# A change to a kernel

A Trainium2 kernel in raw Bass. Each change is traced through the code before it is run; then its result is given, and at the end why.

## The kernel

This version passes the check below. Parts that the changes do not touch are left out, as marked.

~~~python
from collections import namedtuple
from contextlib import ExitStack
import concourse.bass as bass
from concourse import mybir
ALU = mybir.AluOpType
ACT = mybir.ActivationFunctionType
AX = mybir.AxisListType
F32 = mybir.dt.float32
F16 = mybir.dt.float16
BF16 = mybir.dt.bfloat16
I32 = mybir.dt.int32
RMAX = bass.bass_isa.ReduceOp.max
ds = bass.ds
P = 128
BANK = 512
T = 125
WN = 5
WT = T // WN
ROW = 32
WROWS = 8
HALF = WROWS * ROW // P
WPAD = WT + 1
GROUPS = ((0, 7), (7, 6), (13, 7), (20, 6))
GCOLS = 7 * HALF
PARTS = ((0, 13), (13, WT - 13))
CE = 36
SE = 4
NSUB = CE // SE
RING = 3
SPLIT = 4
CHUNK = 4
MAGIC = 12582912.0
PAD_NODE = 4000
HSCALE = 1024.0
TOP = 28000.0
EPS = 1e-5
def record(**fields):
    return namedtuple("Record", list(fields))(**fields)
class Chain:
    def __init__(self, engine, sem):
        self.engine, self.sem, self.base, self.n = engine, sem, 0, 0
    def link(self, instruction):
        self.n += 1
        instruction.then_inc(self.sem, 1)
        self.engine.wait_ge(self.sem, self.base + self.n)
    def turn(self, base):
        self.base, self.n = base, 0
def shapes_of(N, E, D, H, K):
    G = N // T
    NW = N // WN
    RPP = -(-(-(-E // ROW) + WROWS) // P)
    NCH = -(-G // CHUNK)
    s = record(
        N=N, E=E, D=D, H=H, K=K, G=G,
        NW=NW,
        NB=NW // T,
        TB=T // WT,
        M=WN * G,
        RPP=RPP, EPP=RPP * ROW,
        NCH=NCH, chunks=[(n * CHUNK, min(CHUNK, G - n * CHUNK)) for n in range(NCH)],
        RAW=3 * D + 2 * D + 1,
        HW=2 * D + 1)
# ... lines 63 to 65 left out
def place(nc, s, ctx):
    N, G, D, K = s.N, s.G, s.D, s.K
    tensors = {}
    start = (nc.sbuf_base + 63) // 64 * 64
    top = nc.sbuf_usable_end
    size = {F32: 4, I32: 4, F16: 2, BF16: 2}
    def put(at, end, name, rows, cols, dt):
        nbytes = (cols * size[dt] + 31) // 32 * 32
        assert at + nbytes <= end, (name, at + nbytes, end)
        tensors[name] = nc.alloc_sbuf_tensor_at(name, [rows, cols], dt, offset=at)
        return at + nbytes
    def run(at, end, rows):
        for name, r, cols, dt in rows:
            at = put(at, end, name, r, cols, dt)
        return at
    common = run(start, top, [
        ("ident16", P, P, F16), ("identf", P, P, F32), ("ones16", P, P, F16), ("onesf", P, P, F32),
        ("starts", 1, G, I32), ("flag", 1, 2, I32), ("epst", P, 1, F32)])
    digits = run(common, top, [
        ("mT", P, G * HALF * WPAD, F16), ("lT", P, G * HALF * WPAD, F16), ("rel", P, G * CE, F16),
        ("hs", T, G * s.HW, F16), ("iotaR", P, T * GCOLS, F16)])
    n0 = GCOLS
    c_at = run(digits, top, [
        ("om0", P, T * n0, F16), ("om1", P, T * n0, F16), ("ol0", P, T * n0, F16), ("ol1", P, T * n0, F16),
        ("oe0", P, T * SE, BF16), ("oe1", P, T * SE, BF16), ("oe2", P, T * SE, BF16),
        ("fx0", P, 3 * SE * D, F32), ("fx1", P, 3 * SE * D, F32), ("fx2", P, 3 * SE * D, F32),
        ("bt", T, G * T, F16), ("stage", T, s.RAW, F32),
        ("geni", P, 2, I32), ("gen", P, 4, F32), ("genr", P, G, F32), ("zeros", P, 3 * D, F16)])
    assert G * T <= 2 * T * n0
    tensors["osrc"] = nc.alloc_sbuf_tensor_at("osrc", [P, G * T], F16, offset=digits)
    run(c_at, top, [("C", T, G * N, F16)])
    W = WROWS * ROW
    run(digits, top, [
        ("srci", P, s.EPP, I32), ("dsti", P, s.EPP, I32), ("keyf", P, s.EPP, F32),
        ("rowmax", P, s.RPP, F32), ("wfirst", P, s.NW, F32), ("before", P, s.RPP * s.NW, F16),
        ("iota8", P, WROWS, F32), ("rowidx", P, s.NB * WROWS, I32), ("wkey0", P, s.NB, F32),
        ("kw", P, s.NB * W, F32), ("md", P, s.NB * W, F32), ("lod", P, s.NB * W, F32),
        ("m16", P, s.NB * W, F16), ("l16", P, s.NB * W, F16), ("val", P, s.NB * W, F32),
        ("dk", P, G * CE, I32), ("tfirst", P, G, F32), ("relf", P, G * CE, F32), ("vale", P, G * CE, F32),
        ("cnt", P, 2, F32), ("startf", 1, G, F32), ("flagf", 1, 4, F32),
        ("xa", T, G * D, F32), ("xca", T, G * D, F32), ("sqa", T, G * D, F32), ("sta", T, 4 * G, F32)])
    kept = run(common, c_at, [
        ("dinv", T, G, F32), ("growth", T, 1, F32), ("omega", T, 3 * K, F32),
        ("hN", T, G * D, F32), ("Vt", D + 1, 3 * K * D, F32)])
    vecs = run(kept, c_at, [
        ("hc", T, G * D, F32), ("W1t", D, s.H, F32), ("W2t", s.H, D, F32), ("vec", P, 6, F32), ("mv", P, 8, F32),
        ("stats", P, s.NCH * 6, F32), ("ep1", T, 2, F32), ("stc", T, 4 * G, F32), ("tmp", T, s.TB * D, F32)])
    zed = run(vecs, c_at, [("hT", D, N, F32)])
    run(zed, c_at, [("z1", P, N, F32)])
    run(zed, c_at, [("raw0", T, s.TB * s.RAW, F32), ("raw1", T, s.TB * s.RAW, F32)])
    run(vecs, c_at, [("degrow", 1, N, F32)])
    run(vecs, c_at, [("xcc", T, G * D, F32), ("sqc", T, G * D, F32), ("vabs", D, 3 * K * D, F32)])
    run(kept, c_at, [
        ("vs0", T, G * 2 * D, F16), ("vs1", T, G * 2 * D, F16), ("bB", T, G * D, F32), ("hTc", D + 1, N, F32),
# ... lines 120 to 122 left out
    def dram(name, shape):
        return nc.dram_tensor(name, shape, F32, kind="Internal").ap()
    return record(
        ps=ctx.enter_context(nc.psum_tensor("ps", [P, 8 * BANK], F32)),
        key_dram=dram("key_dram", [P * s.RPP, ROW]), h_dram=dram("h_dram", [T, G * D]),
        raw_dram=dram("raw_dram", [G * T, s.RAW]), res_dram=dram("res_dram", [T, G * D]), **tensors)
def tiles3(ap, inner):
    return ap.rearrange("p (i c) -> p i c", c=inner)
def wide(ap, n):
    return ap.unsqueeze(2).broadcast_to([ap.shape[0], ap.shape[1], n])
def layernorm(nc, dve, chain, s, xs, xc, sq, st, out, variance_ready, std_ready):
    G, D = s.G, s.D
# ... lines 135 to 139 left out
    chain.link(nc.vector.tensor_tensor(sq[:, :], xc[:, :], xc[:, :], ALU.mult))
    nc.vector.tensor_reduce(var, sq3, AX.X, ALU.add).then_inc(variance_ready, 1)
    dve.wait_ge(std_ready, 1)
    chain.link(nc.vector.reciprocal(rstd, st[:, 2 * G:3 * G]))
    chain.link(nc.vector.tensor_tensor(xc3, xc3, wide(rstd, D), ALU.mult))
    chain.link(nc.vector.tensor_scalar(out[:, :], xc[:, :], 0.0, None, ALU.max))
def layernorm_root(nc, act, s, b, st, variance_ready, std_ready):
    G = s.G
    act.wait_ge(variance_ready, 1)
    nc.scalar.activation(st[:, 2 * G:3 * G], st[:, G:2 * G], ACT.Sqrt, bias=b.epst[0:T, :],
                         scale=1.0 / s.D).then_inc(std_ready, 1)
def keys_phase(nc, s, b, A, sem):
    N, G, D, E, NB, NW, RPP, EPP = s.N, s.G, s.D, s.E, s.NB, s.NW, s.RPP, s.EPP
    W = WROWS * ROW
    full, rest = E // EPP, E % EPP
# ... lines 155 to 162 left out
    dve_own, pool_own = sem("dve_own_a"), sem("pool_own_a")
    ps = b.ps
    with nc.Block() as block:
        @block.sync
        def _(sp):
            sp.dma_start(tiles3(b.xa[:, :], D), A.x.rearrange("(i p) c -> p i c", p=T)).then_inc(x_in, 16)
            sp.wait_ge(pads_set, 2)
            loads = 0
# ... lines 171 to 182 left out
            with sp.Fori(0, G) as i:
                first = sp.value_load(b.starts[0:1, ds(i, 1)], min_val=0, max_val=E - P * CE)
                sp.dma_start(b.dk[:, ds(i * CE, CE)],
                             A.dst[ds(first, P * CE)].rearrange("(p c) -> p c", p=P)).then_inc(targets_in, 16)
            sp.wait_ge(targets_in, 16 * G)
            sp.wait_ge(h_stored, 16)
            sp.wait_ge(key_stored, 16)
        @block.gpsimd
        def _(pool):
# ... lines 192 to 210 left out
            nc.gpsimd.memset(b.lT[:, :], -1.0).then_inc(ident_made, 1)
            nc.gpsimd.memset(tiles3(b.hs[:, :], s.HW)[:, :, 2 * D:], 1.0).then_inc(ident_made, 1)
            nc.gpsimd.memset(b.cnt[:, :], 0.0).then_inc(ident_made, 1)
            nc.gpsimd.memset(b.flagf[:, :], 0.0).then_inc(ident_made, 1)
# ... lines 215 to 224 left out
        def _(pe):
# ... lines 226 to 246 left out
            nc.tensor.matmul(ps[0:1, 0:2], b.onesf[:, 0:1], b.cnt[:, :], start=True,
                             stop=True).then_inc(count_summed, 1)
        @block.scalar
        def _(act):
            act.wait_ge(ident_made, 1)
            layernorm_root(nc, act, s, b, b.sta, var_a, std_a)
        @block.vector
        def _(dve):
            chain = Chain(dve, dve_own)
            link = chain.link
            dve.wait_ge(edges_in, 16 * 2 * (bool(full) + bool(rest)))
            nc.vector.scalar_tensor_tensor(b.keyf[:, :], b.dsti[:, :], float(N), b.srci[:, :], ALU.mult,
                                           ALU.add).then_inc(key_made, 1)
            link(nc.vector.tensor_reduce(b.rowmax[:, :], tiles3(b.dsti[:, :], ROW), AX.X, ALU.max))
            dve.wait_ge(iotas_made, 5)
# ... lines 262 to 265 left out
            for j in range(NB):
                nc.vector.tensor_scalar(b.rowidx[0:T, j * WROWS:(j + 1) * WROWS], b.iota8[0:T, :],
                                        ps[0:T, j:j + 1], None, ALU.add).then_inc(rows_made, 1)
            nc.vector.tensor_scalar(b.starts[0:1, :], ps[0:1, BANK:BANK + G], float(ROW), float(E - P * CE),
                                    ALU.mult, ALU.min).then_inc(starts_made, 1)
            dve.wait_ge(x_in, 16)
            layernorm(nc, dve, chain, s, b.xa, b.xca, b.sqa, b.sta, b.xca, var_a, std_a)
# ... lines 273 to 288 left out
            link(nc.vector.scalar_tensor_tensor(lod, md, -float(T), kw, ALU.mult, ALU.add))
            nc.vector.tensor_scalar(b.l16[0:T, :], lod, -1.0, float(P), ALU.max, ALU.min).then_inc(digits_made, 1)
            nc.vector.tensor_scalar(b.m16[0:T, :], md, -1.0, float(P), ALU.max, ALU.min).then_inc(digits_made, 1)
            link(nc.vector.tensor_scalar(val, md, s.M - 0.5, None, ALU.is_le))
            nc.vector.scalar_tensor_tensor(kw, md, -0.5, val, ALU.is_ge, ALU.mult,
                                           accum_out=b.cnt[0:T, 0:1]).then_inc(counted, 1)
            dve.wait_ge(targets_in, 16 * G)
            link(nc.vector.tensor_tensor(tiles3(b.relf[:, :], CE), tiles3(b.dk[:, :], CE), wide(b.tfirst[:, :], CE),
                                         ALU.subtract))
            link(nc.vector.tensor_scalar(b.vale[:, :], b.relf[:, :], T - 0.5, None, ALU.is_le))
            link(nc.vector.tensor_scalar(b.rel[:, :], b.relf[:, :], -1.0, float(P), ALU.max, ALU.min))
            nc.vector.scalar_tensor_tensor(b.relf[:, :], b.relf[:, :], -0.5, b.vale[:, :], ALU.is_ge, ALU.mult,
                                           accum_out=b.cnt[:, 1:2]).then_inc(counted, 1)
            for t, turn in enumerate((b.mT, b.lT)):
                dve.wait_ge(turned, t + 1)
                view = turn[:, :].rearrange("p (i w h) -> p i w h", h=HALF, w=WPAD)
                for j in range(NB):
                    for h in range(HALF):
                        at = (2 + 3 * t) * BANK + (j * HALF + h) * P
                        link(nc.vector.tensor_copy(view[:, j * s.TB:(j + 1) * s.TB, 0:WT, h],
                                                   tiles3(ps[:, at:at + T], WT)))
            dve.wait_ge(count_summed, 1)
            link(nc.vector.tensor_scalar(b.flagf[:, 0:2], ps[0:1, 0:2], float(E), None, ALU.is_equal))
            link(nc.vector.tensor_tensor(b.flag[:, 0:1], b.flagf[:, 0:1], b.flagf[:, 1:2], ALU.mult))
def finish_tile(nc, s, b, pe, i, q):
    G, D = s.G, s.D
    pe.wait_ge(q.bt_made, 2 * i + 3)
    for k in range(G):
        last = nc.tensor.matmul(b.ps[0:T, 7 * BANK + 3 * D:7 * BANK + s.RAW], b.bt[:, k * T:(k + 1) * T],
                                b.hs[:, k * s.HW:(k + 1) * s.HW], start=(k == 0), stop=(k == G - 1))
    last.then_inc(q.sums_made, 1)
    for n, (k0, kn) in enumerate(s.chunks):
        before = n - 3 if n >= 3 else max(c for c in range(s.NCH) if c % 3 == n) - s.NCH
        pe.wait_ge(q.c_stored, i * s.NCH + (before + 1 + 3))
        for k in range(k0, k0 + kn):
            at = (4 + n % 3) * BANK + (k - k0) * T
            last = nc.tensor.matmul(b.ps[0:T, at:at + T], b.bt[:, k * T:(k + 1) * T], b.ident16[0:T, 0:T],
                                    start=True, stop=True)
        last.then_inc(q.c_turned, 1)
def start_counts(act, q):
    act.sem_inc(q.c_stored, 3)
    act.sem_inc(q.bt_made, 1)
    act.sem_inc(q.staged, 1)
    act.sem_inc(q.c_turned, 1)
    act.sem_inc(q.raw_stored, 16)
def store_tile(nc, s, b, act, i, q, C3):
    act.wait_ge(q.sums_made, i + 1)
    act.wait_ge(q.raw_stored, 16 * i + 16)
    nc.scalar.activation(b.stage[:, :], b.ps[0:T, 7 * BANK:7 * BANK + s.RAW], ACT.Copy).then_inc(q.staged, 1)
    for n, (k0, kn) in enumerate(s.chunks):
        act.wait_ge(q.c_turned, i * s.NCH + n + 2)
        at = (4 + n % 3) * BANK
        nc.scalar.activation(b.C[:, ds(i * s.N + k0 * T, kn * T)], b.ps[0:T, at:at + kn * T],
                             ACT.Copy).then_inc(q.c_stored, 1)
    act.wait_ge(q.staged, i + 2)
    act.dma_start(b.raw_dram[ds(i * T, T), :], b.stage[:, :]).then_inc(q.raw_stored, 16)
def feature_parts(nc, pool, chain, fx, n):
    fx3 = fx[:, :].rearrange("p (t c) -> p t c", t=3)
    hi = fx[:, :].bitcast(BF16).rearrange("p (t c two) -> p t c two", t=3, two=2)
    chain.link(nc.gpsimd.tensor_tensor(fx3[:, 1, 0:n], fx3[:, 0, 0:n], hi[:, 0, 0:n, 1], ALU.subtract))
    return nc.gpsimd.tensor_tensor(fx3[:, 2, 0:n], fx3[:, 1, 0:n], hi[:, 1, 0:n, 1], ALU.subtract)
def feature_view(fx, slot_edges, e, D):
    return fx[:, :].bitcast(BF16).rearrange("p (t j c two) -> p t j c two", t=3, j=slot_edges, two=2)[:, :, e, :, 1]
def counts_sems(sem, tag):
    names = ("groups_made", "groups_used", "zeros_set", "waited", "bt_made", "sums_made", "c_turned", "c_stored", "staged",
             "raw_stored", "feats_in0", "feats_in1", "feats_in2", "feats_split", "hots_made", "sub_used", "act_own", "dve_own", "pool_own")
    return record(**{n: sem(n + tag) for n in names})
def sorted_counts(nc, s, b, A, q):
    N, G, D, E, M = s.N, s.G, s.D, s.E, s.M
    fx, oe = (b.fx0, b.fx1, b.fx2), (b.oe0, b.oe1, b.oe2)
    om, ol = (b.om0, b.om1), (b.ol0, b.ol1)
    feats_in = (q.feats_in0, q.feats_in1, q.feats_in2)
    def sync(sp):
        with sp.Fori(0, G) as i:
            first = sp.value_load(b.starts[0:1, ds(i, 1)], min_val=0, max_val=E - P * CE)
            feats = A.edge_attr[ds(first, P * CE), :].rearrange("(p c) d -> p c d", p=P)
            for k in range(NSUB):
                sp.wait_ge(q.sub_used, i * NSUB + k + 1)
                sp.dma_start(fx[k % RING][:, 0:SE * D].rearrange("p (c d) -> p c d", d=D),
                             feats[:, k * SE:(k + 1) * SE, :]).then_inc(feats_in[k % RING], 16)
    def gpsimd(pool):
        chain = Chain(pool, q.pool_own)
        with pool.Fori(0, G) as i:
            chain.turn(i * NSUB)
            for k in range(NSUB):
                pool.wait_ge(feats_in[k % RING], 16 * (i * (NSUB // RING) + k // RING + 1))
                feature_parts(nc, pool, chain, fx[k % RING], SE * D).then_inc(q.feats_split, 1)
    def vector(dve):
        iota3 = tiles3(b.iotaR[:, :], GCOLS)
        def group(i, g):
            w0, wn = GROUPS[g][0], GROUPS[g][1] * HALF
            at = i * (HALF * WPAD) + w0 * HALF
            dve.wait_ge(q.groups_used, i * 4 + g + 1)
            for digit, hot, rows in ((b.mT, om, M), (b.lT, ol, T)):
                last = nc.vector.tensor_tensor(
                    tiles3(hot[g % 2][:, 0:rows * wn], wn),
                    digit[:, ds(at, wn)].unsqueeze(1).broadcast_to([P, rows, wn]),
                    iota3[:, 0:rows, 0:wn], ALU.is_equal)
            last.then_inc(q.groups_made, 1)
        def sub(i, k):
            dve.wait_ge(q.sub_used, i * NSUB + k + 1)
            nc.vector.tensor_tensor(
                tiles3(oe[k % RING][:, :], SE),
                b.rel[:, ds(i * CE + k * SE, SE)].unsqueeze(1).broadcast_to([P, T, SE]),
                iota3[:, 0:T, 0:SE], ALU.is_equal).then_inc(q.hots_made, 1)
        with dve.Fori(0, G) as i:
            group(i, 0)
            group(i, 1)
            for k in range(SPLIT):
                sub(i, k)
            group(i, 2)
            group(i, 3)
            for k in range(SPLIT, NSUB):
                sub(i, k)
    def tensor(pe):
        pe.sem_inc(q.groups_used, 2)
        pe.sem_inc(q.sub_used, RING)
        def part(i, p):
            if p:
                pe.wait_ge(q.bt_made, i * 2 + 2)
            else:
                pe.wait_ge(q.bt_made, i * 2 + 1)
            for g in (2 * p, 2 * p + 1):
                pe.wait_ge(q.groups_made, i * 4 + g + 1)
                w0, wn = GROUPS[g]
                cols = wn * HALF
                o_m, o_l = tiles3(om[g % 2][:, 0:M * cols], cols), tiles3(ol[g % 2][:, 0:T * cols], cols)
                for w in range(min(wn, WT - w0)):
                    at = (w0 - PARTS[p][0] + w) * P
                    for h in range(HALF):
                        last = nc.tensor.matmul(b.ps[0:T, at:at + M], o_l[:, :, w * HALF + h],
                                                o_m[:, :, w * HALF + h], start=(h == 0), stop=(h == HALF - 1))
                last.then_inc(q.groups_used, 1)
        def sub(i, k):
            if k == 0:
                pe.wait_ge(q.staged, i + 1)
            pe.wait_ge(q.hots_made, i * NSUB + k + 1)
            pe.wait_ge(q.feats_split, i * NSUB + k + 1)
            hot = tiles3(oe[k % RING][:, :], SE)
            for e in range(SE):
                n = k * SE + e
                last = nc.tensor.matmul(
                    b.ps[0:T, 7 * BANK:7 * BANK + 3 * D].rearrange("p (t c) -> p t c", t=3), hot[:, :, e],
                    feature_view(fx[k % RING], SE, e, D), start=(n == 0), stop=(n == CE - 1))
            last.then_inc(q.sub_used, 1)
        with pe.Fori(0, G) as i:
            part(i, 0)
            for k in range(SPLIT):
                sub(i, k)
            part(i, 1)
            for k in range(SPLIT, NSUB):
                sub(i, k)
            finish_tile(nc, s, b, pe, i, q)
    def scalar(act):
        start_counts(act, q)
        with act.Fori(0, G) as i:
            act.wait_ge(q.c_turned, i * s.NCH + 1)
            for p in range(2):
                act.wait_ge(q.groups_used, 2 + i * 4 + 2 * p + 2)
                w0, real = PARTS[p]
                counts = b.ps[0:T, 0:real * P].rearrange("p (w m) -> p w m", m=P)[:, :, 0:M]
                counts = counts.rearrange("p w (d k) -> p w d k", k=G)
                to = b.bt[:, :].rearrange("p (k w d) -> p w d k", d=WN, w=WT)[:, w0:w0 + real]
                nc.scalar.activation(to, counts, ACT.Copy).then_inc(q.bt_made, 1)
            store_tile(nc, s, b, act, i, q, None)
        act.wait_ge(q.raw_stored, 16 * G + 16)
    return record(sync=sync, gpsimd=gpsimd, vector=vector, tensor=tensor, scalar=scalar)
def counts_phase(nc, s, b, A, sem):
    fast = sorted_counts(nc, s, b, A, counts_sems(sem, "_sorted"))
    slow = general_counts(nc, s, b, A, counts_sems(sem, "_any"))
    def either(engine, one, other):
        covered = engine.value_load(b.flag[0:1, 0:1], min_val=0, max_val=1)
        with engine.If(covered == 1):
            one(engine)
        with engine.Else():
            other(engine)
    with nc.Block() as block:
        @block.sync
        def _(sp):
            either(sp, fast.sync, slow.sync)
        @block.gpsimd
        def _(pool):
            either(pool, fast.gpsimd, slow.gpsimd)
        @block.vector
        def _(dve):
            either(dve, fast.vector, slow.vector)
        @block.tensor
        def _(pe):
            either(pe, fast.tensor, slow.tensor)
        @block.scalar
        def _(act):
            either(act, fast.scalar, slow.scalar)
def general_counts(nc, s, b, A, q):
    N, G, D, E = s.N, s.G, s.D, s.E
    full, rest = E // P, E % P
    turns = full + bool(rest)
    def steps(engine, step):
        with engine.Fori(0, G) as i:
            step.before(i)
            with engine.Fori(0, full) as j:
                step(i, i * turns + j, j * P, P)
            if rest:
                step(i, i * turns + full, full * P, rest)
            step.after(i)
    class Step:
        def __init__(self, body, before=lambda i: None, after=lambda i: None):
            self.body, self.before, self.after = body, before, after
        def __call__(self, *a):
            self.body(*a)
    def sync(sp):
        def load(i, n, at, rows):
            sp.wait_ge(q.sub_used, n + 1)
            sp.dma_start(b.geni[0:rows, 0:1], A.src[ds(at, rows)].unsqueeze(1)).then_inc(q.feats_in0, 16)
            sp.dma_start(b.geni[0:rows, 1:2], A.dst[ds(at, rows)].unsqueeze(1)).then_inc(q.feats_in0, 16)
            sp.dma_start(b.fx0[0:rows, 0:D], A.edge_attr[ds(at, rows), :]).then_inc(q.feats_in0, 16)
        steps(sp, Step(load))
    def gpsimd(pool):
        chain = Chain(pool, q.pool_own)
        chain.link(nc.gpsimd.memset(b.fx0[:, :], 0.0))
        chain.link(nc.gpsimd.memset(b.zeros[:, :], 0.0))
        pool.sem_inc(q.zeros_set, 1)
        pool.sem_inc(q.sub_used, 1)
        def split(i, n, at, rows):
            chain.turn(n + 2)
            pool.wait_ge(q.feats_in0, 48 * (n + 1))
            feature_parts(nc, pool, chain, b.fx0, D).then_inc(q.feats_split, 1)
        steps(pool, Step(split))
    def vector(dve):
        chain = Chain(dve, q.dve_own)
        first, iota = b.gen[:, 2:3], tiles3(b.iotaR[:, :], GCOLS)[:, :, 0]
# ... lines 519 to 521 left out
        for k in range(G):
            chain.link(nc.vector.memset(b.genr[:, k:k + 1], float(k * T)))
        per = 4
        def hots(i, n, at, rows):
            chain.turn(G + 3 + i + n * per)
            dve.wait_ge(q.feats_in0, 48 * (n + 1))
            chain.link(nc.vector.tensor_copy(b.gen[0:rows, 0:2], b.geni[0:rows, :]))
            chain.link(nc.vector.tensor_tensor(b.gen[0:rows, 3:4], b.gen[0:rows, 1:2], first[0:rows], ALU.subtract))
            chain.link(nc.vector.tensor_scalar(b.oe1[0:rows, 0:T], iota[0:rows], b.gen[0:rows, 3:4], None, ALU.is_equal))
            for k in range(G):
                last = nc.vector.tensor_scalar(b.osrc[0:rows, k * T:(k + 1) * T], iota[0:rows],
                                               b.genr[0:rows, k:k + 1], b.gen[0:rows, 0:1], ALU.add, ALU.is_equal)
            chain.link(last)
            dve.sem_inc(q.hots_made, 1)
            dve.wait_ge(q.sub_used, n + 2)
            dve.sem_inc(q.waited, 1)
        def next_tile(i):
            chain.turn(G + 3 + i + (i + 1) * turns * per)
            chain.link(nc.vector.tensor_scalar(first, first, float(T), None, ALU.add))
        steps(dve, Step(hots, after=next_tile))
    def tensor(pe):
        features = b.ps[0:T, 7 * BANK:7 * BANK + 3 * D]
        def all_zero(first):
            for k in range(G):
                nc.tensor.matmul(b.ps[0:T, k * P:k * P + T], b.zeros[:, 0:T], b.zeros[:, 0:T],
                                 start=first, stop=not first, skip_group_check=True)
            return nc.tensor.matmul(features, b.zeros[:, 0:T], b.zeros[:, :], start=first, stop=not first,
                                    skip_group_check=True)
        def open_tile(i):
            pe.wait_ge(q.zeros_set, 1)
            pe.wait_ge(q.staged, i + 1)
            pe.wait_ge(q.c_stored, i * s.NCH + 3)
            all_zero(True)
        def add(i, n, at, rows):
            pe.wait_ge(q.hots_made, n + 1)
            pe.wait_ge(q.feats_split, n + 1)
            for k in range(G):
                nc.tensor.matmul(b.ps[0:T, k * P:k * P + T], b.osrc[0:rows, k * T:(k + 1) * T], b.oe1[0:rows, 0:T],
                                 start=False, stop=False, skip_group_check=True)
            nc.tensor.matmul(features.rearrange("p (t c) -> p t c", t=3), b.oe1[0:rows, 0:T],
                             feature_view(b.fx0, SE, 0, D)[0:rows], start=False, stop=False,
                             skip_group_check=True).then_inc(q.sub_used, 1)
        def close_tile(i):
            all_zero(False).then_inc(q.groups_used, 1)
            finish_tile(nc, s, b, pe, i, q)
        steps(pe, Step(add, before=open_tile, after=close_tile))
    def scalar(act):
        start_counts(act, q)
        with act.Fori(0, G) as i:
            act.wait_ge(q.groups_used, i + 1)
            counts = b.ps[0:T, 0:G * P].rearrange("p (k m) -> p k m", m=P)[:, :, 0:T]
            nc.scalar.activation(tiles3(b.bt[:, :], T), counts, ACT.Copy).then_inc(q.bt_made, 2)
            store_tile(nc, s, b, act, i, q, None)
        act.wait_ge(q.raw_stored, 16 * G + 16)
    return record(sync=sync, gpsimd=gpsimd, vector=vector, tensor=tensor, scalar=scalar)
def batchnorm_dve(nc, dve, link, b, rows, vec0, var_ready, std_ready, coeffs_ready):
    mv, vec, at = b.mv[0:rows, :], b.vec[0:rows, :], vec0
    nc.vector.bn_aggr(mv[:, 0:2], b.stats[0:rows, :]).then_inc(var_ready, 1)
    dve.wait_ge(std_ready, 1)
    link(nc.vector.reciprocal(mv[:, 3:4], mv[:, 2:3]))
    link(nc.vector.tensor_tensor(mv[:, 4:5], mv[:, 3:4], vec[:, at + 1:at + 2], ALU.mult))
    link(nc.vector.tensor_tensor(mv[:, 5:6], mv[:, 0:1], mv[:, 4:5], ALU.mult))
    nc.vector.tensor_tensor(mv[:, 6:7], vec[:, at + 2:at + 3], mv[:, 5:6], ALU.subtract).then_inc(coeffs_ready, 1)
def perceptron_phase(nc, s, b, A, sem):
    N, G, D, H, K, NCH, RAW, TB = s.N, s.G, s.D, s.H, s.K, s.NCH, s.RAW, s.TB
    ps = b.ps
# ... lines 588 to 598 left out
    dve_own, eps_used = sem("dve_own_c"), sem("eps_used")
    raw = (b.raw0, b.raw1)
    V = ((A.V1, A.c1), (A.V2, A.c2), (A.V3, A.c3))
    vectors = ((A.b1, H), (A.gamma1, H), (A.beta1, H), (A.b2, D), (A.gamma2, D), (A.beta2, D))
    n_weights = 3 + len(vectors) + 3 * (K + 1)
    def col(v):
        return v.unsqueeze(1)
    with nc.Block() as block:
        @block.sync
        def _(sp):
# ... lines 609 to 615 left out
            sp.wait_ge(h_turned, NCH)
            sp.dma_start(tiles3(b.hc[:, :], D), A.x.rearrange("(i p) c -> p i c", p=T)).then_inc(x_in, 16)
            sp.wait_ge(res_made, 1)
            sp.dma_start(b.res_dram, b.hc[:, :]).then_inc(res_stored, 16)
            sp.wait_ge(res_stored, 16)
        @block.gpsimd
        def _(pool):
# ... lines 623 to 626 left out
            for n, (v, rows) in enumerate(vectors):
                pool.dma_start(b.vec[0:rows, n:n + 1], col(v)).then_inc(weights_in, 16)
            pool.wait_ge(rows_set, 1)
            for layer, (w, c) in enumerate(V):
# ... lines 631 to 639 left out
        def _(pe):
            pe.wait_ge(weights_in, 16 * n_weights)
            nc.tensor.matmul(ps[0:T, 7 * BANK + G:7 * BANK + G + 1], b.onesf[0:1, 0:T], b.ep1[0:1, 0:1], start=True,
                             stop=True).then_inc(eps_wide, 1)
            for n, (k0, kn) in enumerate(s.chunks):
                for k in range(G):
# ... lines 646 to 664 left out
            for n, (k0, kn) in enumerate(s.chunks):
# ... lines 666 to 668 left out
                nc.tensor.matmul(ps[:, (2 + n % 2) * BANK:(2 + n % 2) * BANK + kn * T], b.W1t[:, :],
                                 b.hT[:, k0 * T:(k0 + kn) * T], start=True, stop=True).then_inc(z1_made, 1)
            for n, (k0, kn) in enumerate(s.chunks):
                pe.wait_ge(a1_made, n + 1)
                if n >= 2:
                    pe.wait_ge(z2_copied, n - 1)
                nc.tensor.matmul(ps[0:D, (4 + n % 2) * BANK:(4 + n % 2) * BANK + kn * T], b.W2t[:, :],
                                 b.z1[:, k0 * T:(k0 + kn) * T], start=True, stop=True).then_inc(z2_made, 1)
            for n, (k0, kn) in enumerate(s.chunks):
                pe.wait_ge(a2_made, n + 1)
# ... lines 679 to 731 left out
        def _(dve):
            chain = Chain(dve, dve_own)
            link = chain.link
            dve.wait_ge(eps_wide, 1)
            link(nc.vector.tensor_scalar(b.ep1[:, 1:2], ps[0:T, 7 * BANK + G:7 * BANK + G + 1], 1.0, None, ALU.add))
            dve.sem_inc(eps_used, 1)
            dve.wait_ge(h_in, 16)
            for j in range(s.NB):
                dve.wait_ge(raw_in[j % 2], 16 * (j // 2 + 1))
                r3 = raw[j % 2][:, :].rearrange("p (u c) -> p u c", c=RAW)
                t3, hj = tiles3(b.tmp[:, :], D), b.hc[:, j * TB * D:(j + 1) * TB * D]
                deg = b.stc[:, 0:TB]
                link(nc.vector.tensor_scalar(deg, r3[:, :, 5 * D], 1.0, None, ALU.max))
                link(nc.vector.reciprocal(deg, deg))
                link(nc.vector.tensor_tensor(t3, r3[:, :, 3 * D:4 * D], r3[:, :, 4 * D:5 * D], ALU.add))
                link(nc.vector.scalar_tensor_tensor(t3, t3, 1.0 / HSCALE, r3[:, :, 0:D], ALU.mult, ALU.add))
                link(nc.vector.tensor_tensor(t3, t3, r3[:, :, D:2 * D], ALU.add))
                link(nc.vector.tensor_tensor(t3, t3, r3[:, :, 2 * D:3 * D], ALU.add))
                dve.sem_inc(raw_used, 1)
                link(nc.vector.tensor_tensor(t3, t3, wide(deg, D), ALU.mult))
                link(nc.vector.scalar_tensor_tensor(hj, hj, b.ep1[:, 1:2], b.tmp[:, :], ALU.mult, ALU.add))
            dve.sem_inc(hcat_made, 1)
            dve.wait_ge(deg_turned, 1)
            deg = ps[0:T, 7 * BANK:7 * BANK + G]
            link(nc.vector.tensor_scalar(b.stc[:, 0:G], deg, 1.0, None, ALU.max))
            dve.sem_inc(deg_safe, 1)
            nc.vector.tensor_reduce(b.growth[:, :], b.stc[:, 0:G], AX.X, ALU.max).then_inc(deg_max, 1)
            link(nc.vector.tensor_scalar(b.stc[:, 2 * G:3 * G], deg, 0.5, None, ALU.is_gt))
            dve.wait_ge(deg_root, 1)
            link(nc.vector.reciprocal(b.dinv[:, :], b.stc[:, G:2 * G]))
# ... lines 762 to 786 left out
def chebyshev_phase(nc, s, b, A, sem):
    N, G, D, K, NCH = s.N, s.G, s.D, s.K, s.NCH
    ps = b.ps
# ... lines 790 to 792 left out
    parts_made, max_made, max_all = sem("parts_made"), sem("max_made"), sem("max_all")
    dve_own, waited = sem("dve_own_d"), sem("waited_d")
    vs, tb = (b.vs0, b.vs1), (b.tb0, b.tb1)
    bs = (b.hN, b.bB)
    R = K
    MB, CB = 0, 4
    free = min([4] * (NCH > 4) + [NCH + n - c for n in range(NCH) for c in range(NCH)
                                  if n % 4 == c % 4 and c - n < NCH])
    def rounds(engine, layer, one):
        one(layer, 0, 0)
        with engine.Fori(0, (R - 2) // 2) as t:
            one(layer, 1 + 2 * t, 1)
            one(layer, 2 + 2 * t, 0)
        one(layer, R - 1, 1)
    def is_first(r):
        return isinstance(r, int) and r == 0
    def is_last(r):
        return isinstance(r, int) and r == R - 1
    with nc.Block() as block:
        @block.gpsimd
        def _(pool):
            nc.gpsimd.memset(b.hTc[D:D + 1, :], 1.0).then_inc(ones_set, 1)
            pool.wait_ge(ones_set, 1)
            with pool.Fori(0, 3) as layer:
                with pool.Fori(0, R) as r:
                    n = layer * R + r
                    pool.wait_ge(max_made, n + 1)
                    pool.sem_inc(waited, 1)
                    nc.gpsimd.partition_all_reduce(b.mx[:, 1:2], b.mx[:, 0:1], T, RMAX).then_inc(max_all, 1)
        @block.tensor
# ... lines 823 to 825 left out
            def turn_input(layer):
                pe.wait_ge(x_made, layer + 1)
                for n, (k0, kn) in enumerate(s.chunks):
                    if n >= 4:
                        pe.wait_ge(h_copied, layer * NCH + (n - 3))
                    for k in range(kn):
                        at = (MB + n % 4) * BANK + k * T
                        last = nc.tensor.matmul(ps[0:D, at:at + T], b.hN[:, (k0 + k) * D:(k0 + k + 1) * D],
                                                b.identf[0:T, 0:T], start=True, stop=True)
                    last.then_inc(h_turned, 1)
            def one(layer, r, odd):
                weights = layer * (K * D) + r * D
                def main(n):
                    k0, kn = s.chunks[n]
                    count = (layer * (R - 1) + (r - 1)) * NCH + n
                    pe.wait_ge(main_copied, count + 1)
                    for k in range(G):
                        if n == 0 and k % CHUNK == 0:
                            pe.wait_ge(parts_made, (layer * (R - 1) + (r - 1)) * NCH + k // CHUNK + 1)
                        at = (MB + n % 4) * BANK
                        last = nc.tensor.matmul(ps[:, at:at + kn * T], vs[1 - odd][:, k * 2 * D:(k + 1) * 2 * D],
                                                b.C[:, k * N + k0 * T:k * N + (k0 + kn) * T], start=(k == 0),
                                                stop=(k == G - 1))
                    last.then_inc(main_made, 1)
# ... lines 850 to 884 left out
            def one(layer, r, odd):
                if is_first(r):
                    return
                for n, (k0, kn) in enumerate(s.chunks):
                    act.wait_ge(main_made, (layer * (R - 1) + (r - 1)) * NCH + n + 1)
                    act.wait_ge(combined, (layer * R + r) * NCH + max(n - 1, 0))
                    at = (MB + n % 4) * BANK
                    nc.scalar.activation(tb[n % 2][:, 0:kn * T], ps[:, at:at + kn * T], ACT.Copy).then_inc(
                        main_copied, 1)
# ... lines 894 to 901 left out
        def _(dve):
# ... lines 903 to 909 left out
            def one(layer, r, odd):
# ... lines 911 to 917 left out
                for n, (k0, kn) in enumerate(s.chunks):
# ... lines 919 to 927 left out
                    else:
                        link(nc.vector.tensor_tensor(tiles3(ua, D), tiles3(prop, D), wide(b.gv[:, k0:k0 + kn], D),
                                                     ALU.mult))
                        nc.vector.tensor_tensor(ub, lin, to, ALU.subtract).then_inc(comb_used, 1)
                        dve.wait_ge(comb_used, done + (n + 1 + free))
                        if last_round:
# ... lines 934 to 956 left out
                    nc.vector.tensor_tensor(parts[:, :, D:2 * D], tiles3(ua, D), parts[:, :, 0:D],
                                            ALU.subtract).then_inc(parts_made, 1)
                if last_round:
                    assert chain.n == in_last
# ... lines 961 to 973 left out
def output_phase(nc, s, b, A, sem):
    res_in, out_made, out_stored = sem("res_in"), sem("out_made"), sem("out_stored")
    with nc.Block() as block:
        @block.sync
        def _(sp):
            sp.dma_start(b.bB[:, :], b.res_dram).then_inc(res_in, 16)
            sp.wait_ge(out_made, 1)
            sp.dma_start(A.out.rearrange("(i p) c -> p i c", p=T), tiles3(b.bB[:, :], s.D)).then_inc(out_stored, 16)
            sp.wait_ge(out_stored, 16)
        @block.vector
        def _(dve):
            dve.wait_ge(res_in, 16)
            nc.vector.tensor_tensor(b.bB[:, :], b.bB[:, :], b.hN[:, :], ALU.add).then_inc(out_made, 1)
def gnn_kernel(nc, x, src, dst, edge_attr, eps, W1, b1, gamma1, beta1, W2, b2, gamma2, beta2,
               V1, c1, V2, c2, V3, c3, out):
    A = record(x=x, src=src, dst=dst, edge_attr=edge_attr, eps=eps, W1=W1, b1=b1, gamma1=gamma1,
# ... lines 990 to 992 left out
    with ExitStack() as ctx:
        b = place(nc, s, ctx)
        def sem(name):
            return ctx.enter_context(nc.semaphore(name))
# ... lines 997 to 1001 left out
_INS = ["x", "src", "dst", "edge_attr_64", "L0_gnn_eps", "L0_gnn_W1", "L0_gnn_b1", "L0_gnn_gamma1", "L0_gnn_beta1",
        "L0_gnn_W2", "L0_gnn_b2", "L0_gnn_gamma2", "L0_gnn_beta2", "L1_gnn_W1", "L1_gnn_b1", "L1_gnn_W2", "L1_gnn_b2",
        "L1_gnn_W3", "L1_gnn_b3"]
def kernel(**inputs):
# ... lines 1006 to 1011 left out
    for name in _INS:
        a = _np.ascontiguousarray(inputs[name])
        arrays[f"in_{name}_dram"] = a
        args.append(nc.dram_tensor(f"in_{name}_dram", a.shape, _mybir.dt.from_np(a.dtype), kind="ExternalInput").ap())
    shape = inputs["x"].shape
    args.append(nc.dram_tensor("out_0_dram", shape, _mybir.dt.float32, kind="ExternalOutput").ap())
# ... lines 1018 to 1021 left out
~~~

## The check

Each version is built for the chip and then run in the instruction-level simulator with its race detector on. The run must end, and the outputs must be finite and agree with the reference within bounds. A version can fail by a data race, a semaphore race, a deadlock, NaN or inf, wrong values, a read of memory that it has not written, or a refusal by the build. The simulator fills memory that was never written with NaN and refuses most reads of bytes that still belong to an earlier tile. The race detector takes semaphore waits and drains, with what follows from them, as order. Queue order serves between TensorE's matmuls and transposes, except in the row-tile case below; on another engine it does not order a compute instruction's write after an earlier compute instruction's read, whatever the distance. It also counts as data races, when nothing orders them, two engines on one PSUM bank and 32-partition quadrant, reads included; two matmuls from different row tiles of one tiling mode into one bank and quadrant; and two Pool instructions in which different Q7 cores both read or both write the same 16 partitions, the cores being counted from each operand's start partition. A wait on an engine's compute instruction covers its earlier compute instructions. Most reads of SBUF or PSUM bytes last written under another tensor's name are refused, padding included.

## Change 1, to the kernel above

~~~diff
--- before.py
+++ after.py
@@ -24,10 +24,12 @@
 GCOLS = 7 * HALF
 PARTS = ((0, 13), (13, WT - 13))
 CE = 36
-SE = 4
+SE = 3
 NSUB = CE // SE
-RING = 3
-SPLIT = 4
+RING = 6
+ORDER = (("counts", 0), ("features", 0), ("features", 1), ("counts", 1), ("features", 2), ("features", 3),
+         ("features", 4), ("counts", 2), ("features", 5), ("features", 6), ("counts", 3), ("features", 7),
+         ("features", 8), ("features", 9), ("sums", 0), ("features", 10), ("features", 11), ("turn", 0))
 CHUNK = 4
 MAGIC = 12582912.0
 PAD_NODE = 4000
@@ -87,12 +89,12 @@
     n0 = GCOLS
     c_at = run(digits, top, [
         ("om0", P, T * n0, F16), ("om1", P, T * n0, F16), ("ol0", P, T * n0, F16), ("ol1", P, T * n0, F16),
-        ("oe0", P, T * SE, BF16), ("oe1", P, T * SE, BF16), ("oe2", P, T * SE, BF16),
-        ("fx0", P, 3 * SE * D, F32), ("fx1", P, 3 * SE * D, F32), ("fx2", P, 3 * SE * D, F32),
-        ("bt", T, G * T, F16), ("stage", T, s.RAW, F32),
-        ("geni", P, 2, I32), ("gen", P, 4, F32), ("genr", P, G, F32), ("zeros", P, 3 * D, F16)])
-    assert G * T <= 2 * T * n0
-    tensors["osrc"] = nc.alloc_sbuf_tensor_at("osrc", [P, G * T], F16, offset=digits)
+        *[(f"oe{k}", P, T * SE, BF16) for k in range(RING)],
+        *[(f"fx{k}", P, 2 * SE * D, F32) for k in range(RING)],
+        ("bt", T, G * T, F16), ("stage", T, s.RAW, F32)])
+    run(digits, digits + 4 * T * n0 * 2, [
+        ("osrc", P, G * T, F16), ("geni", P, 2, I32), ("gen", P, 4, F32), ("genr", P, G, F32),
+        ("zeros", P, 3 * D, F16)])
     run(c_at, top, [("C", T, G * N, F16)])
     W = WROWS * ROW
     run(digits, top, [
@@ -310,13 +312,13 @@
             dve.wait_ge(count_summed, 1)
             link(nc.vector.tensor_scalar(b.flagf[:, 0:2], ps[0:1, 0:2], float(E), None, ALU.is_equal))
             link(nc.vector.tensor_tensor(b.flag[:, 0:1], b.flagf[:, 0:1], b.flagf[:, 1:2], ALU.mult))
-def finish_tile(nc, s, b, pe, i, q):
+def sum_tile(nc, s, b, pe, i, q):
     G, D = s.G, s.D
     pe.wait_ge(q.bt_made, 2 * i + 3)
     for k in range(G):
-        last = nc.tensor.matmul(b.ps[0:T, 7 * BANK + 3 * D:7 * BANK + s.RAW], b.bt[:, k * T:(k + 1) * T],
-                                b.hs[:, k * s.HW:(k + 1) * s.HW], start=(k == 0), stop=(k == G - 1))
-    last.then_inc(q.sums_made, 1)
+        nc.tensor.matmul(b.ps[0:T, 7 * BANK + 3 * D:7 * BANK + s.RAW], b.bt[:, k * T:(k + 1) * T],
+                                b.hs[:, k * s.HW:(k + 1) * s.HW], start=False, stop=False, skip_group_check=True)
+def turn_tile(nc, s, b, pe, i, q):
     for n, (k0, kn) in enumerate(s.chunks):
         before = n - 3 if n >= 3 else max(c for c in range(s.NCH) if c % 3 == n) - s.NCH
         pe.wait_ge(q.c_stored, i * s.NCH + (before + 1 + 3))
@@ -332,7 +334,7 @@
     act.sem_inc(q.c_turned, 1)
     act.sem_inc(q.raw_stored, 16)
 def store_tile(nc, s, b, act, i, q, C3):
-    act.wait_ge(q.sums_made, i + 1)
+    act.wait_ge(q.c_turned, i * s.NCH + 2)
     act.wait_ge(q.raw_stored, 16 * i + 16)
     nc.scalar.activation(b.stage[:, :], b.ps[0:T, 7 * BANK:7 * BANK + s.RAW], ACT.Copy).then_inc(q.staged, 1)
     for n, (k0, kn) in enumerate(s.chunks):
@@ -343,21 +345,28 @@
     act.wait_ge(q.staged, i + 2)
     act.dma_start(b.raw_dram[ds(i * T, T), :], b.stage[:, :]).then_inc(q.raw_stored, 16)
 def feature_parts(nc, pool, chain, fx, n):
-    fx3 = fx[:, :].rearrange("p (t c) -> p t c", t=3)
-    hi = fx[:, :].bitcast(BF16).rearrange("p (t c two) -> p t c two", t=3, two=2)
-    chain.link(nc.gpsimd.tensor_tensor(fx3[:, 1, 0:n], fx3[:, 0, 0:n], hi[:, 0, 0:n, 1], ALU.subtract))
-    return nc.gpsimd.tensor_tensor(fx3[:, 2, 0:n], fx3[:, 1, 0:n], hi[:, 1, 0:n, 1], ALU.subtract)
-def feature_view(fx, slot_edges, e, D):
-    return fx[:, :].bitcast(BF16).rearrange("p (t j c two) -> p t j c two", t=3, j=slot_edges, two=2)[:, :, e, :, 1]
+    x, rest = fx[:, 0:n], fx[:, SE * 64:SE * 64 + n]
+    x_bits = x.bitcast(BF16).rearrange("p (c two) -> p c two", two=2)
+    rest_bits = rest.bitcast(BF16).rearrange("p (c two) -> p c two", two=2)
+    chain.link(nc.gpsimd.tensor_tensor(rest, x, x_bits[:, :, 1], ALU.subtract))
+    return nc.gpsimd.tensor_tensor(rest_bits[:, :, 0], rest, rest_bits[:, :, 1], ALU.subtract)
+def feature_products(nc, s, b, hot, fx, e, rows, start, stop):
+    D, at = s.D, 7 * BANK
+    bits = fx[:, :].bitcast(BF16)
+    upper = bits[:, 2 * e * D:2 * (e + 1) * D].rearrange("p (c two) -> p c two", two=2)[0:rows, :, 1]
+    nc.tensor.matmul(b.ps[0:T, at:at + D], hot, upper, start=start, stop=False, skip_group_check=True)
+    return nc.tensor.matmul(b.ps[0:T, at + D:at + 3 * D], hot,
+                            bits[0:rows, 2 * (SE + e) * D:2 * (SE + e + 1) * D], start=False, stop=stop,
+                            skip_group_check=True)
 def counts_sems(sem, tag):
-    names = ("groups_made", "groups_used", "zeros_set", "waited", "bt_made", "sums_made", "c_turned", "c_stored", "staged",
-             "raw_stored", "feats_in0", "feats_in1", "feats_in2", "feats_split", "hots_made", "sub_used", "act_own", "dve_own", "pool_own")
+    names = ("groups_made", "groups_used", "zeros_set", "waited", "bt_made", "c_turned", "c_stored", "staged",
+             "raw_stored", *[f"feats_in{k}" for k in range(RING)], "feats_split", "hots_made", "sub_used", "act_own", "dve_own", "pool_own")
     return record(**{n: sem(n + tag) for n in names})
 def sorted_counts(nc, s, b, A, q):
     N, G, D, E, M = s.N, s.G, s.D, s.E, s.M
-    fx, oe = (b.fx0, b.fx1, b.fx2), (b.oe0, b.oe1, b.oe2)
+    fx, oe = (b.fx0, b.fx1, b.fx2, b.fx3, b.fx4, b.fx5), (b.oe0, b.oe1, b.oe2, b.oe3, b.oe4, b.oe5)
     om, ol = (b.om0, b.om1), (b.ol0, b.ol1)
-    feats_in = (q.feats_in0, q.feats_in1, q.feats_in2)
+    feats_in = (q.feats_in0, q.feats_in1, q.feats_in2, q.feats_in3, q.feats_in4, q.feats_in5)
     def sync(sp):
         with sp.Fori(0, G) as i:
             first = sp.value_load(b.starts[0:1, ds(i, 1)], min_val=0, max_val=E - P * CE)
@@ -392,33 +401,27 @@
                 b.rel[:, ds(i * CE + k * SE, SE)].unsqueeze(1).broadcast_to([P, T, SE]),
                 iota3[:, 0:T, 0:SE], ALU.is_equal).then_inc(q.hots_made, 1)
         with dve.Fori(0, G) as i:
-            group(i, 0)
-            group(i, 1)
-            for k in range(SPLIT):
-                sub(i, k)
-            group(i, 2)
-            group(i, 3)
-            for k in range(SPLIT, NSUB):
-                sub(i, k)
+            for kind, n in ORDER:
+                if kind == "counts":
+                    group(i, n)
+                elif kind == "features":
+                    sub(i, n)
     def tensor(pe):
         pe.sem_inc(q.groups_used, 2)
         pe.sem_inc(q.sub_used, RING)
-        def part(i, p):
-            if p:
-                pe.wait_ge(q.bt_made, i * 2 + 2)
-            else:
-                pe.wait_ge(q.bt_made, i * 2 + 1)
-            for g in (2 * p, 2 * p + 1):
-                pe.wait_ge(q.groups_made, i * 4 + g + 1)
-                w0, wn = GROUPS[g]
-                cols = wn * HALF
-                o_m, o_l = tiles3(om[g % 2][:, 0:M * cols], cols), tiles3(ol[g % 2][:, 0:T * cols], cols)
-                for w in range(min(wn, WT - w0)):
-                    at = (w0 - PARTS[p][0] + w) * P
-                    for h in range(HALF):
-                        last = nc.tensor.matmul(b.ps[0:T, at:at + M], o_l[:, :, w * HALF + h],
-                                                o_m[:, :, w * HALF + h], start=(h == 0), stop=(h == HALF - 1))
-                last.then_inc(q.groups_used, 1)
+        def group(i, g):
+            if g % 2 == 0:
+                pe.wait_ge(q.bt_made, i * 2 + (g // 2 + 1))
+            pe.wait_ge(q.groups_made, i * 4 + g + 1)
+            w0, wn = GROUPS[g]
+            cols = wn * HALF
+            o_m, o_l = tiles3(om[g % 2][:, 0:M * cols], cols), tiles3(ol[g % 2][:, 0:T * cols], cols)
+            for w in range(min(wn, WT - w0)):
+                at = (w0 - PARTS[g // 2][0] + w) * P
+                for h in range(HALF):
+                    last = nc.tensor.matmul(b.ps[0:T, at:at + M], o_l[:, :, w * HALF + h],
+                                            o_m[:, :, w * HALF + h], start=(h == 0), stop=(h == HALF - 1))
+            last.then_inc(q.groups_used, 1)
         def sub(i, k):
             if k == 0:
                 pe.wait_ge(q.staged, i + 1)
@@ -427,18 +430,18 @@
             hot = tiles3(oe[k % RING][:, :], SE)
             for e in range(SE):
                 n = k * SE + e
-                last = nc.tensor.matmul(
-                    b.ps[0:T, 7 * BANK:7 * BANK + 3 * D].rearrange("p (t c) -> p t c", t=3), hot[:, :, e],
-                    feature_view(fx[k % RING], SE, e, D), start=(n == 0), stop=(n == CE - 1))
+                last = feature_products(nc, s, b, hot[:, :, e], fx[k % RING], e, P, n == 0, n == CE - 1)
             last.then_inc(q.sub_used, 1)
         with pe.Fori(0, G) as i:
-            part(i, 0)
-            for k in range(SPLIT):
-                sub(i, k)
-            part(i, 1)
-            for k in range(SPLIT, NSUB):
-                sub(i, k)
-            finish_tile(nc, s, b, pe, i, q)
+            for kind, n in ORDER:
+                if kind == "counts":
+                    group(i, n)
+                elif kind == "features":
+                    sub(i, n)
+                elif kind == "sums":
+                    sum_tile(nc, s, b, pe, i, q)
+                else:
+                    turn_tile(nc, s, b, pe, i, q)
     def scalar(act):
         start_counts(act, q)
         with act.Fori(0, G) as i:
@@ -541,29 +544,32 @@
         steps(dve, Step(hots, after=next_tile))
     def tensor(pe):
         features = b.ps[0:T, 7 * BANK:7 * BANK + 3 * D]
-        def all_zero(first):
+        def counts_zero(first):
             for k in range(G):
-                nc.tensor.matmul(b.ps[0:T, k * P:k * P + T], b.zeros[:, 0:T], b.zeros[:, 0:T],
-                                 start=first, stop=not first, skip_group_check=True)
-            return nc.tensor.matmul(features, b.zeros[:, 0:T], b.zeros[:, :], start=first, stop=not first,
-                                    skip_group_check=True)
+                last = nc.tensor.matmul(b.ps[0:T, k * P:k * P + T], b.zeros[:, 0:T], b.zeros[:, 0:T],
+                                        start=first, stop=not first, skip_group_check=True)
+            return last
+        def features_zero(first):
+            nc.tensor.matmul(features, b.zeros[:, 0:T], b.zeros[:, :], start=first, stop=not first,
+                             skip_group_check=True)
         def open_tile(i):
             pe.wait_ge(q.zeros_set, 1)
             pe.wait_ge(q.staged, i + 1)
             pe.wait_ge(q.c_stored, i * s.NCH + 3)
-            all_zero(True)
+            counts_zero(True)
+            features_zero(True)
         def add(i, n, at, rows):
             pe.wait_ge(q.hots_made, n + 1)
             pe.wait_ge(q.feats_split, n + 1)
             for k in range(G):
                 nc.tensor.matmul(b.ps[0:T, k * P:k * P + T], b.osrc[0:rows, k * T:(k + 1) * T], b.oe1[0:rows, 0:T],
                                  start=False, stop=False, skip_group_check=True)
-            nc.tensor.matmul(features.rearrange("p (t c) -> p t c", t=3), b.oe1[0:rows, 0:T],
-                             feature_view(b.fx0, SE, 0, D)[0:rows], start=False, stop=False,
-                             skip_group_check=True).then_inc(q.sub_used, 1)
+            feature_products(nc, s, b, b.oe1[0:rows, 0:T], b.fx0, 0, rows, False, False).then_inc(q.sub_used, 1)
         def close_tile(i):
-            all_zero(False).then_inc(q.groups_used, 1)
-            finish_tile(nc, s, b, pe, i, q)
+            counts_zero(False).then_inc(q.groups_used, 1)
+            sum_tile(nc, s, b, pe, i, q)
+            features_zero(False)
+            turn_tile(nc, s, b, pe, i, q)
         steps(pe, Step(add, before=open_tile, after=close_tile))
     def scalar(act):
         start_counts(act, q)
@@ -745,8 +751,9 @@
                 link(nc.vector.reciprocal(deg, deg))
                 link(nc.vector.tensor_tensor(t3, r3[:, :, 3 * D:4 * D], r3[:, :, 4 * D:5 * D], ALU.add))
                 link(nc.vector.scalar_tensor_tensor(t3, t3, 1.0 / HSCALE, r3[:, :, 0:D], ALU.mult, ALU.add))
-                link(nc.vector.tensor_tensor(t3, t3, r3[:, :, D:2 * D], ALU.add))
-                link(nc.vector.tensor_tensor(t3, t3, r3[:, :, 2 * D:3 * D], ALU.add))
+                lower = r3[:, :, D:3 * D].rearrange("p u (c two) -> p u c two", two=2)
+                link(nc.vector.tensor_tensor(t3, t3, lower[:, :, :, 1], ALU.add))
+                link(nc.vector.tensor_tensor(t3, t3, lower[:, :, :, 0], ALU.add))
                 dve.sem_inc(raw_used, 1)
                 link(nc.vector.tensor_tensor(t3, t3, wide(deg, D), ALU.mult))
                 link(nc.vector.scalar_tensor_tensor(hj, hj, b.ep1[:, 1:2], b.tmp[:, :], ALU.mult, ALU.add))
~~~

### Trace

1. The diff in order.
 - Constants: SE 4→3, so NSUB is 12; RING 3→6; SPLIT is replaced by ORDER.
 - place: six `oe` and six `fx` (now 2 parts of SE*D); osrc, geni, gen, genr and zeros are laid over om0..ol1.
 - finish_tile becomes sum_tile (bank 7, `start=False`) and turn_tile (banks 4-6); sums_made goes.
 - store_tile waits on c_turned.
 - feature_parts works in place; feature_products issues two matmuls into bank 7.
 - counts_sems: sums_made out, feats_in3..5 in.
 - sorted vector and tensor follow ORDER.
 - general tensor: all_zero is split and the closing order changes.
 - perceptron reads interleaved columns D:3D.

2. Constants and ring. The initial `pe.sem_inc(q.sub_used, RING)` gives 6. SP waits `i * NSUB + k + 1`: at i=0, k=0 it needs 1; k=5 needs 6; k=6 needs 7, meaning sub 0 is used; k=11 needs 12, meaning sub 5 is used. Tile 1, k=0 needs 13, meaning sub 6, the last user of slot 0, is used. DVE applies the same rule to `oe`. Pool waits `16 * (i * (NSUB // RING) + k // RING + 1)`: slot 0 gives 16 at k=0, 32 at k=6, 48 at tile 1. One DMA per slot is in flight per semaphore, so partial increments of two DMAs cannot mix. `sub_used` sits on PE's last matmul of a sub, which waited for `feats_split` and `hots_made`, so a refill is ordered after Pool and PE reads.

3. Space. Each `oe` is 125*3*2 = 750, padded 768; six are 4608 against 3*1024. With D = 64 (step 5), each `fx` is 1536; six are 9216, the same as 3*3072. About 1.5 KiB is added and the general-path tensors' bytes leave the list, so growth is near 1 KiB; N is not printed. The windows need N to be a multiple of 625, and M = 5G columns in a 128-wide slot need G at most 25. At that extreme: common 1728, through iotaR 18784, through stage 54272, C ends at 210528 counted from the aligned base. Against 208 KiB = 212992 that leaves 2464 bytes for the base. No overflow is shown.

4. The overlay. The window is 4*125*14*2 = 14000 bytes. At G=25 osrc takes 6272, then 32, 32, 128 and 384: it fits. Could one run read om0 bytes as osrc? `either` runs one branch only. In the general branch geni is filled by DMA, genr by `memset`, zeros by Pool `memset` before `zeros_set`, osrc by `hots`. The initial write of gen column 2 lies in left-out lines; the hunk does not touch them. iotaR is below `digits`, hence not covered.

5. feature_parts. `rest = fx[:, SE * 64:...]` starts at element 192; products read bf16 `2 * (SE + e) * D`, which is 384 + 128e at D=64. The literal 64 agrees only with D=64; the input is named "edge_attr_64", and RAW = 321 then fits one bank. The first subtract writes rest and is linked, so its completion is awaited. The second reads each fp32 word and writes bf16 into the low half of that same word. Does the write spoil a later input? Element c touches only word c, and the upper half, read as `rest_bits[:, :, 1]`, is not written. The first truncation leaves at most 16 significant bits, the second at most 8, which bf16 holds exactly for normal numbers. Operands are SBUF and all start at partition 0, so each Q7 core keeps its own partitions.

6. feature_products and the written bits of bank 7. At n=0 the upper matmul has start=True. The Trainium skill's PSUM page says first_mm clears the bits of the whole 2 KiB bank over the written quadrants; 125 rows cover all four. The second matmul, columns 64..191, finds clear bits and overwrites. Sums at columns 192..320 come later with start=False: k=0 overwrites, k=1 onwards adds. Does any later start in bank 7 wipe them? `n == 0` occurs once per tile, and features 10 and 11 after the sums use start=False on other columns. So the interleaving accumulates correctly. Sums never carry stop, but the same page says last_mm has no observable effect; all these matmuls set `skip_group_check=True`, so no group check is shown to be met.

7. ORDER on PE and DVE. Both engines take the counts and features in the same sequence. DVE's counts 2 needs groups_used 4i+3: the initial 2 plus group 0. Counts 0 of tile 1 needs 5: group 2 of tile 0. PE group 0 waits bt_made 2i+1, group 2 waits 2i+2, as the removed `part` did. Sums come after counts 3 and wait 2i+3; ACT's second copy needs groups_used 4i+6, already produced. Could ACT be stuck in store_tile of tile i-1? From PE that needs only turns of i-1, which PE issued earlier, and each turn waits only for ACT stores. No cycle results, on the last tile either.

8. store_tile. c_turned begins at 1; tile 0 waits 2, the end of chunk 0; a middle tile waits i*NCH+2. Does this cover features 11 and the sums? Both precede turn 0 on PE, and the TensorE page says matmuls complete in program order. Bank 7 is rewritten only after `staged` i+1. ACT reads bank 7 while PE turns chunks in banks 4-6, so no bank is shared. The ACT sem_inc on c_turned precedes PE's turns through bt_made. bt is rewritten only after c_turned i*NCH+1, all turns of the former tile, later than the sums.

9. General path. counts_zero returns its last matmul, so `.then_inc(q.groups_used, 1)` is valid and covers the adds. open_tile clears bank 7 through features_zero(True), with columns 192..320 left clear; adds run with start=False; sum_tile overwrites at k=0 and accumulates; features_zero(False) adds zero before turns. ACT copies counts meanwhile from banks up to G*128 columns, at most 3200 for G=25, below bank 7 at 3584. fx0 is wholly memset by Pool before the first load, and rest is written before PE reads rows of it. oe1 has 375 columns, enough for T.

10. Perceptron. PSUM column D+2c holds the low half (third part), D+2c+1 the upper (second part). `lower[:, :, :, 1]` then `[..., 0]` adds second, then third: the old order. Both links remain, so the chain count is unchanged. The raw tile is released after both.

11. Names and operands. No printed use of finish_tile, feature_view, SPLIT or sums_made survives; the semaphores grow by two per set, four in all. A stationary operand stepping 3 bf16 and a moving operand stepping 2 from offset 2 bytes are element-aligned. `bitcast` on a slice keeps a contiguous last dim; whether the builder adds conditions is not shown.

12. Weighing. No certain fault was found. The riskiest access is the sums accumulating with start=False among open features in bank 7; it is closed by start=True at n=0, met once per tile before them, with `staged` ahead of it. Residual doubt lies in SBUF space and builder checks. The forecast is a pass.

Verdict before the run: it passes the check (chance of passing: 87 in 100).

### Result

The version passed the check.

## Why change 1 passed

A near version failed with a data race:

~~~text
PsumBankConflict: PSUM bank conflict (core 0): Activation READ(ps) and the earlier PE WRITE(ps) both use PSUM bank 7, partitions 0-31, and nothing orders them: the earlier instruction is PE instruction #324 and engine Activation is only synchronized with PE instructions through #312.
Prior Instruction I-1665 :  PE Matmult out=[dt.float32@ps_set+3648:[[4096, 125], [1, 128]]] in=[dt.bfloat16@fx5_76_set+640:[[768, 128], [1, 128]], dt.bfloat16@oe5_70_set+2:[[375, 128], [3, 125]]] start_tensor_calc=False stop_tensor_calc=True tile_size=(128, 128) tile_position=(0, 0)  update:S[sub_used_sorted]++1
[cut]
~~~

From that version to this one:

~~~diff
--- before.py
+++ after.py
@@ -317,7 +317,6 @@
     pe.wait_ge(q.bt_made, 2 * i + 3)
     for k in range(G):
-        last = nc.tensor.matmul(b.ps[0:T, 7 * BANK + 3 * D:7 * BANK + s.RAW], b.bt[:, k * T:(k + 1) * T],
+        nc.tensor.matmul(b.ps[0:T, 7 * BANK + 3 * D:7 * BANK + s.RAW], b.bt[:, k * T:(k + 1) * T],
                                 b.hs[:, k * s.HW:(k + 1) * s.HW], start=False, stop=False, skip_group_check=True)
-    last.then_inc(q.sums_made, 1)
 def turn_tile(nc, s, b, pe, i, q):
     for n, (k0, kn) in enumerate(s.chunks):
@@ -336,5 +335,5 @@
     act.sem_inc(q.raw_stored, 16)
 def store_tile(nc, s, b, act, i, q, C3):
-    act.wait_ge(q.sums_made, i + 1)
+    act.wait_ge(q.c_turned, i * s.NCH + 2)
     act.wait_ge(q.raw_stored, 16 * i + 16)
     nc.scalar.activation(b.stage[:, :], b.ps[0:T, 7 * BANK:7 * BANK + s.RAW], ACT.Copy).then_inc(q.staged, 1)
@@ -361,5 +360,5 @@
                             skip_group_check=True)
 def counts_sems(sem, tag):
-    names = ("groups_made", "groups_used", "zeros_set", "waited", "bt_made", "sums_made", "c_turned", "c_stored", "staged",
+    names = ("groups_made", "groups_used", "zeros_set", "waited", "bt_made", "c_turned", "c_stored", "staged",
              "raw_stored", *[f"feats_in{k}" for k in range(RING)], "feats_split", "hots_made", "sub_used", "act_own", "dve_own", "pool_own")
     return record(**{n: sem(n + tag) for n in names})
~~~

Bank 7 holds both the feature products and the `sums`, and Activation copies the whole of `7 * BANK:7 * BANK + s.RAW`. `ORDER` now issues `("sums", 0)` before features 10 and 11, so completion of the sums no longer means that bank 7 is finished. What keeps it right is `act.wait_ge(q.c_turned, i * s.NCH + 2)`: `c_turned` starts at 1, so this value is reached by the first chunk of `turn_tile`, issued after features 11. TensorE matmuls complete in program order, as the Trainium skill's TensorE page states, so that increment covers every bank 7 write of the tile. The turns themselves use banks 4 to 6.

The near version waited on `sums_made`. Its message says that Activation was synchronized through PE #312 while the write was #324. Those 12 instructions are features 10 and 11: two subs, three edges, two matmuls each. I-1665 reads `fx5` at 640 and `oe5` at 2, the last edge of sub 11. The original kernel was protected because `finish_tile` ran the sums after all features.

The rule, one PSUM bank and quadrant for two engines only when ordered, comes from the message and the skill's PSUM page. In the general path `features_zero(False)` also follows `sum_tile`, so the near version had the same gap there; no message shown reports it.

On a chip. No chip run of this version is shown, and a pass in the simulator leaves that open.

The trace in hindsight. The forecast was right. Step 8 decided it: it tied `i*NCH+2` to the end of chunk 0 and saw that features 11 and the sums both come earlier on PE. Step 6 rightly closed the written-bits risk. Step 9 is false in "ACT copies counts meanwhile": `sum_tile` first waits `bt_made` for 2i+3, which that copy supplies, so the copy is finished before `features_zero(False)` is issued; the conclusion stands. The 640 offset in the near message confirms D = 64, on which steps 3 and 5 relied. The pass settles the doubts on space and on builder checks of the bitcasts, in the simulator's build. Step 4 left the initial write of `gen` column 2 to left-out lines.

To carry over. When matmuls into a shared PSUM bank are reordered, check that the semaphore releasing the other engine's read sits on or after the last write to that whole bank, in the quadrants read, that does not itself wait for the read, not merely after the group it is named for.
